# A change to a kernel

A Trainium2 kernel in raw Bass. Each change is traced through the code before it is run; then its result is given, and at the end why.

## The inputs

From the reference program:

~~~python
kernel_name = 'mk_conv_attn_hybrid_d2_conv_nchw384_r4_64b4a9'
~~~

The reference program's inputs, by name, type and shape:

~~~text
x: float32 [32, 96, 28, 28]
L0_conv_gate_w: float32 [96, 4]
L0_conv_gate_b: float32 [4]
L0_conv_w1: float32 [4, 96, 96]
L0_conv_b1: float32 [4, 96]
L0_conv_w2: float32 [4, 96, 96]
L0_conv_b2: float32 [4, 96]
L1_attn_qkv_w: float32 [96, 288]
L1_attn_qkv_b: float32 [288]
L1_attn_proj_w: float32 [96, 96]
L1_attn_proj_b: float32 [96]
L1_attn_lambda_k1: float32 [12, 8]
L1_attn_lambda_v1: float32 [12, 8]
L1_attn_lambda_k2: float32 [12, 8]
L1_attn_lambda_v2: float32 [12, 8]
L1_ffn_W1: float32 [384, 96]
L1_ffn_b1: float32 [384]
L1_ffn_W2: float32 [96, 384]
L1_ffn_b2: float32 [96]
~~~

## The kernel

This version passes the check below. Parts that the changes do not touch are left out, as marked.

~~~python
from contextlib import ExitStack
import numpy as np
import concourse.bass as bass
from concourse import mybir
ALU = mybir.AluOpType
ACT = mybir.ActivationFunctionType
AX = mybir.AxisListType
F32 = mybir.dt.float32
F16 = mybir.dt.float16
BF16 = mybir.dt.bfloat16
I32 = mybir.dt.int32
P = 128
BATCH, C, HW = 32, 96, 784
# ... lines 14 to 17 left out
E = 4
HID = E * C
TILES = HID // P
# ... lines 21 to 23 left out
UNIT = 4
UNITS = BATCH // UNIT
# ... lines 26 to 35 left out
QGROUPS = 5
QB = BATCH // QGROUPS
QIMAGES = QGROUPS * QB
W1_GS = HID // QGROUPS
W2_GS = C // QGROUPS
QMAX = 128.0
Q_EPS = 1e-5
Q_CLIP = float(np.float32(QMAX - Q_EPS))
# ... lines 44 to 49 left out
PARTS = 3
B_ROWS = PARTS * E
(K_ID, K_GAUSS, K_HEAD, K_GROUP, K_OWN, K_EXPERT, K_PART, K_PART96, K_LAST, K_DIFF, K_RANK, K_SEL, K_END) = np.cumsum(
    [0, P, C, C, C, C, (TILES + 1) * E, 2, 2, C + 1, 2 * PAIR_ROWS, SIDE, 2 + E]).tolist()
def shape_constants():
# ... lines 55 to 66 left out
    for n in range(PARTS):
# ... lines 68 to 70 left out
        k[C + n, K_PART96:K_PART96 + 2] = n >= 1, n >= 2
# ... lines 72 to 86 left out
def wait_count(eng, sem, count):
    if isinstance(count, int) and count <= 0:
        return
    eng.wait_ge(sem, count)
# ... lines 91 to 93 left out
def build(nc, x, gate_w, gate_b, w1, b1, w2, b2, qkv_w, qkv_b, proj_w, proj_b,
          lk1, lv1, lk2, lv2, W1, fb1, W2, fb2, consts, out):
    with ExitStack() as ctx:
# ... lines 97 to 102 left out
        S = [ctx.enter_context(nc.psum_tensor(f"slot{k}", [P, 2, 512], F32)) for k in range(4)]
        def one_other(r):
            return (1, 3) if r == 0 else (3, 1)
        def halves(k, rows):
            return S[k][0:rows, :, 0:HALF]
# ... lines 108 to 111 left out
        con = sb("con", [P, K_END])
        ident = con[:, K_ID:K_ID + P]
# ... lines 114 to 118 left out
        w1_hi = sb("w1_hi", [C, HID], F16)
        w1_lo = sb("w1_lo", [C, HID], F16)
# ... lines 121 to 138 left out
        W1b = sb("W1b", [C + PARTS, HID], BF16)
        fb1r = sb("fb1r", [C + PARTS, HID])
        W2_raw = sb("W2_raw", [C, HID])
# ... lines 142 to 146 left out
        part_b = sb("part_b", [P, HID])
        part_h = sb("part_h", [P, HID], BF16)
        part_c = sb("part_c", [P, HID])
# ... lines 150 to 153 left out
        big = sb("big", [C + PARTS, BATCH, 2, HW], F16)
        x_all = big[0:C, :, :, :].rearrange("p b s n -> p (b s n)").bitcast(F32).rearrange(
# ... lines 156 to 161 left out
        ymax = sb("ymax", [P, QIMAGES * TILES])
        y2max = sb("y2max", [C, QIMAGES])
        gn_st = sb("gn_st", [C, 2, UNIT, 2, 6])
        gn_mv = sb("gn_mv", [C, 2, UNIT, 2])
        gn_sq = sb("gn_sq", [C, 2, UNIT])
        gn_nm = sb("gn_nm", [C, UNITS])
        spare = stage[0:C, 5376:5376 + HALF].bitcast(F16)
        gn_nmean = sb("gn_nmean", [C, UNITS, UNIT])
        gn_var = sb("gn_var", [C, UNITS, UNIT])
        gn_eps = sb("gn_eps", [C, 1])
        zg = stage[0:C, 1960:1960 + 2 * UNIT * ZW].rearrange("p (a j w) -> p a j w", a=2, w=ZW)
# ... lines 173 to 178 left out
        seen = sb("seen", [ROWS, 2, GATES])
# ... lines 180 to 209 left out
        t2T = [sb(f"t2T{r}", [C, HW]) for r in range(2)]
# ... lines 211 to 219 left out
        tc_buf = xs
        qv = xn
# ... lines 222 to 236 left out
        bigones_ready = sem("bigones_ready")
# ... lines 238 to 240 left out
        pool_step = sem("pool_step")
# ... lines 242 to 250 left out
        parts_split = sem("parts_split")
# ... lines 252 to 254 left out
        act_moment = sem("act_moment")
        act_mv_ready = sem("act_mv_ready")
# ... lines 257 to 296 left out
        ln_mean = [sem("ln1_mean"), sem("ln2_mean")]
        ln_var = [sem("ln1_var"), sem("ln2_var")]
        ln_rstd = [sem("ln1_rstd"), sem("ln2_rstd")]
# ... lines 300 to 348 left out
        o_stored = [sem(f"o_stored{r}") for r in range(2)]
        block = ctx.enter_context(nc.Block())
        x_bcn = x.rearrange("b c h w -> b c (h w)")
        out_bcn = out.rearrange("b c h w -> b c (h w)")
        FIRST, LAST = 4, BATCH
        N_GATE_PARAMS = 3
        TWO_ONES = float(np.frombuffer(np.array([1.0, 1.0], np.float16).tobytes(), np.float32)[0])
# ... lines 356 to 358 left out
        def _(sp):
            for r in range(2):
                sp.dma_start(x_all[:, 4 * r:4 * r + 4, :],
                             x_bcn[4 * r:4 * r + 4].rearrange("b c n -> c b n")).then_inc(x_loaded[r], 16)
            for u in range(2, UNITS - 1):
                sp.wait_ge(x_loaded[u % 2], 16 * (u // 2))
                sp.dma_start(x_all[:, u * UNIT:(u + 1) * UNIT, :],
                             x_bcn[u * UNIT:(u + 1) * UNIT].rearrange("b c n -> c b n")).then_inc(x_loaded[u % 2], 16)
            for b, before, done in ((BATCH - 4, x_loaded[1], x_loaded[1]), (BATCH - 2, x_loaded[0], x_tail)):
                sp.wait_ge(before, 16 * (UNITS // 2 - (before is x_loaded[1])))
                sp.dma_start(x_all[:, b:b + 2, :], x_bcn[b:b + 2].rearrange("b c n -> c b n")).then_inc(done, 16)
            for r in range(2):
                sp.dma_start(xs[r][:, :], x_bcn[r]).then_inc(xs_loaded[r], 16)
            def step(m, r, load=True):
                i = 2 * m + r
                if load:
                    wait_count(sp, yx_ready, i + 1)
                    sp.dma_start(xs[r][:, :], x_bcn[i + 2]).then_inc(xs_loaded[r], 16)
                if not isinstance(i, int) or i >= 2:
                    sp.wait_ge(t2T_evac, i - 1)
                    sp.dma_start(out_bcn[i - 2], t2T[r][:, :]).then_inc(t2T_stored[r], 16)
            for m in range(FIRST // 2):
                for r in range(2):
                    step(m, r)
            with sp.Fori(FIRST // 2, LAST // 2 - 1) as m:
                for r in range(2):
                    step(m, r)
            for m in (LAST // 2 - 1, LAST // 2):
                for r in range(2):
# ... lines 388 to 407 stand in the diff
            sp.dma_start(t2_tail[:, 0:QB, :],
                         out_bcn[QIMAGES - QB:QIMAGES].rearrange("b c n -> c b n")).then_inc(tail_loaded, 16)
# ... lines 410 to 416 stand in the diff
            for r in range(2):
                sp.wait_ge(tail_stored[r], 16 * (QB // 2))
                sp.wait_ge(o_stored[r], 16 * FINISHED)
        @block.gpsimd
        def _(pool):
            nc.gpsimd.memset(ones_b[:, :], 1.0).then_inc(ones_ready, 1)
            nc.gpsimd.memset(ones_f[:, :], 1.0).then_inc(ones_ready, 1)
            nc.gpsimd.memset(minus_one[:, :], -1.0).then_inc(ones_ready, 1)
            nc.gpsimd.memset(ln_eps[:, :], LN_EPS).then_inc(ones_ready, 1)
            nc.gpsimd.memset(pow_half[:, :], -0.5).then_inc(ones_ready, 1)
            nc.gpsimd.memset(projb[:, :], 0.0).then_inc(ones_ready, 1)
            nc.gpsimd.memset(gn_eps[:, :], GN_EPS).then_inc(ones_ready, 1)
            pool.wait_ge(ones_ready, CONSTS_SET[1] - 2)
# ... lines 430 to 433 left out
            def gn_power(u):
                b0 = u * UNIT
                scale, shift = gn_scale[:, b0:b0 + UNIT], gn_shift[:, b0:b0 + UNIT]
                gwv = gw[:, :].rearrange("p (a e) -> p a e", a=1).to_broadcast([C, UNIT, E])
                def each(v):
                    return v.rearrange("p (n a) -> p n a", a=1).to_broadcast([C, UNIT, E])
                pool.wait_ge(gn_var_ready, u + 1)
                nc.gpsimd.tensor_tensor(scale, gn_var[:, u, :], pow_half[0:C, 0:UNIT],
                                        ALU.pow).then_inc(gn_rstd, 1)
                pool.wait_ge(gn_rstd, u + 1)
                if u >= 2:
                    pool.wait_ge(unit_gated, u - 1)
                nc.gpsimd.tensor_tensor(zg[:, u % 2, :, G_COLS - E:G_COLS], gwv, each(scale),
                                        ALU.mult).then_inc(gn_coef, 1)
                pool.wait_ge(gn_nmean_ready, u + 1)
                nc.gpsimd.tensor_tensor(shift, gn_nmean[:, u, :], scale, ALU.mult).then_inc(gn_shifted, 1)
                pool.wait_ge(gn_shifted, u + 1)
                g, j0 = b0 // GATE, b0 % GATE * E
                nc.gpsimd.tensor_tensor(sg[0:C, g, j0:j0 + UNIT * E].rearrange("p (j e) -> p j e", e=E), gwv,
                                        each(shift), ALU.mult).then_inc(gn_shares, 1)
# ... lines 454 to 458 left out
            def bf16_parts(src, rows, width, masks):
                b, h, c = part_b[rows, 0:width], part_h[rows, 0:width], part_c[rows, 0:width]
                then(nc.gpsimd.tensor_copy(h, src))
                then(nc.gpsimd.tensor_scalar(c, h, masks[:, 0:1], None, ALU.mult))
                then(nc.gpsimd.tensor_tensor(b, src, c, ALU.subtract))
            def bf16_rest(dst, rows, width, masks):
                b, h, c = part_b[rows, 0:width], part_h[rows, 0:width], part_c[rows, 0:width]
                then(nc.gpsimd.tensor_copy(h, b))
                then(nc.gpsimd.tensor_scalar(c, h, masks[:, 1:2], None, ALU.mult))
                then(nc.gpsimd.tensor_tensor(b, b, c, ALU.subtract))
                nc.gpsimd.tensor_copy(dst, b).then_inc(parts_split, 1)
            def xn_rest(r, i):
# ... lines 471 to 494 stand in the diff
                                        ALU.add).then_inc(ln_var[n], 1)
                pool.wait_ge(ln_var[n], b + 1)
                nc.gpsimd.tensor_tensor(ln_rs[n][:, :], ln_ve[n][:, :], pow_half[0:TOK, 0:CHUNKS],
                                        ALU.pow).then_inc(ln_rstd[n], 1)
            def step(m, r, next_=True):
                i = 2 * m + r
                if next_:
                    xn_rest(1 - r, i + 1)
                rstd(0, i)
# ... lines 504 to 509 stand in the diff
                    step(m, r)
            step(LAST // 2 - 1, 0)
            step(LAST // 2 - 1, 1, next_=False)
        @block.scalar
        def _(act):
            def load(dst, src):
                act.dma_start(dst, src).then_inc(params_loaded, 16)
            act.dma_start(con[:, :], consts).then_inc(gate_params, 16)
            act.dma_start(gw[:, :], gate_w).then_inc(gate_params, 16)
            act.dma_start(sg[C:C + 1, :, :].rearrange("p g (j e) -> p (g j) e", e=E),
                          gate_b.rearrange("(a b e) -> a b e", a=1, b=1).to_broadcast(
                              [1, BATCH, E])).then_inc(gate_params, 16)
# ... lines 522 to 524 left out
            for n in range(PARTS):
                load(b2r[n * E:(n + 1) * E, :], b2)
            load(qkvw[0:C, :], qkv_w)
            load(qkvw[C:C + 1, :], qkv_b.rearrange("(a n) -> a n", a=1))
            load(projw[:, :], proj_w)
            for n, l in enumerate((lk1, lv1, lk2, lv2)):
                load(lam[:, n:n + 1], l.rearrange("h (d a) -> (h d) a", a=1))
            load(W1_raw[:, :, :], W1.rearrange("(t p) c -> p t c", p=P))
            load(fb1r[C:C + PARTS, :], fb1.rearrange("(a n) -> a n", a=1).to_broadcast([PARTS, HID]))
            load(W2_raw[:, :], W2)
            load(fb2c[:, :], fb2.rearrange("(c a) -> c a", a=1))
            act.wait_ge(*CONSTS_SET)
            act.dma_start(projb[0:1, :], proj_b.rearrange("(a n) -> a n", a=1)).then_inc(projb_loaded, 16)
            def statistics(u):
                if u < UNITS - 1:
                    act.wait_ge(x_loaded[u % 2], 16 * (u // 2 + 1))
# ... lines 541 to 551 stand in the diff
                                     scale=-float(np.sqrt(HW))).then_inc(act_mv_ready, 1)
            def squares(u):
                act.wait_ge(gn_group, u + 1)
                nc.scalar.activation(gn_sq[:, u % 2, :], S[0][0:C, u % 2, 16:16 + UNIT],
                                     ACT.Square).then_inc(gn_sq_ready, 1)
                act.wait_ge(gn_between, u + 1)
                nc.scalar.activation(gn_var[:, u, :], S[0][0:C, u % 2, 1:2 * UNIT:2], ACT.Identity,
                                     bias=gn_eps[:, :]).then_inc(gn_var_ready, 1)
                nc.scalar.activation(gn_nmean[:, u, :], S[0][0:C, u % 2, 0:2 * UNIT:2], ACT.Copy,
                                     scale=-1.0).then_inc(gn_nmean_ready, 1)
            def logit_rows(g):
                act.wait_ge(lbias_sum, g + 1)
                nc.scalar.copy(lbias[:, g:g + 1], S[0][0:ROWS, 1, 24:25]).then_inc(lbias_ready, 1)
                act.wait_ge(unit_gated, 2 * g + 2)
                act.wait_ge(lbias_ready, g + 1)
                nc.scalar.activation(lrow[g][:, :], S[1][0:ROWS, g % 2, 0:PIECE], ACT.Identity,
                                     bias=lbias[:, g:g + 1]).then_inc(lrow_ready, 1)
            def gate_exps(g, n):
                act.wait_ge(gate_exp_in, 2 * g + n + 1)
                o = (ge[:, :, :], gm[:, 5, :])[n]
                nc.scalar.activation(o, o, ACT.Exp).then_inc(gate_exp, 1)
            def norm_first(i):
                act.wait_ge(gn_shifted, 1)
                nc.scalar.activation(xn[i][:, :], x_all[:, i, :], ACT.Identity, scale=gn_scale[:, i:i + 1],
# ... lines 576 to 614 stand in the diff
                ins = nc.scalar.activation(
# ... lines 616 to 621 stand in the diff
                    wait_count(act, z_ready, 3 * (i - 1))
                    wait_count(act, xn_lo_ready, i - 1)
                else:
                    wait_apart(act, z_ready, 3 * (i - 1), act_passed)
                    wait_apart(act, xn_lo_ready, i - 1, act_passed)
                nc.scalar.activation(xn[r][:, :], xs[r][:, :], ACT.Identity, scale=gn_scale[:, bass.ds(i, 1)],
                                     bias=gn_shift[:, bass.ds(i, 1)]).then_inc(xn_ready, 1)
                wait_apart(act, xn_ready, i + 1, act_passed)
                nc.scalar.copy(xn_hi[r][:, :], xn[r][:, :]).then_inc(xn_hi_ready, 1)
            def channels(dst, k):
                return (dst.rearrange("p (j t) -> p j t", t=TOK),
                        flat(k)[0:C, 0:CHUNKS * P].rearrange("p (j t) -> p j t", t=P)[:, :, 0:TOK])
            def step(m, r, experts=True, attend=True, out_=True, ffn=True, next_=True, between=False):
                i = 2 * m + r
                one, other = one_other(r)
                def relu(t, n):
                    act.wait_ge(z_ready, 3 * i + n + 1)
                    nc.scalar.activation(hT[:, t, :].rearrange("p (a n) -> p a n", a=2),
                                         halves((0, one, 2)[t], P),
                                         ACT.Relu, scale=w1_unit[:, t:t + 1],
                                         bias=b1c[:, t:t + 1]).then_inc(h_ready, 1)
                def exp_kv(q, k, j0, n):
                    act.wait_ge(kv_ready, 2 * (i - 1) + q + 1)
                    nc.scalar.activation(ekv[:, j0:j0 + n, :], chunks(k, n, 256, 2 * C), ACT.Exp,
                                         bias=minus_one[:, :]).then_inc(e_ready, 1)
                if between:
                    for n, t in enumerate((0, 2, 1)):
# ... lines 649 to 654 stand in the diff
                    relu(2, 2)
                if attend:
                    act.wait_ge(x1T_ready, i)
                    nc.scalar.copy(*channels(xh1T[0:C, :], 0)).then_inc(xh1T_ready, 1)
                if out_:
                    act.wait_ge(t2p_ready, i - 1)
                    wait_count(act, t2T_stored[r], 16 * (m - 1))
                    nc.scalar.copy(*channels(t2T[r][:, :], one)).then_inc(t2T_evac, 1)
                if attend:
                    exp_kv(0, other, 0, CH_A)
                    exp_kv(1, 0, CH_A, CHUNKS - CH_A)
                if out_ and ffn:
                    wait_apart(act, x2p_ready, i - 1, act_passed)
                    nc.scalar.copy(*channels(big[0:C, i - 2, 0, :], other)).then_inc(hi_ready, 1)
                if experts and next_:
                    norm_image(m + r, 1 - r, i + 1)
                if between:
                    act.wait_ge(signs_ready, 1)
                    nc.scalar.copy(W2last[:, :], W2b[:, TILES - 1, :])
                    gate_exps(1, 0)
                if attend:
                    act.wait_ge(stp_ready, i)
# ... lines 677 to 683 stand in the diff
            step(0, 0, attend=False, out_=False, between=True, next_=False)
            for i in range(1, FIRST):
                step(i // 2, i % 2, out_=i >= 2)
                if i == 2:
                    gate_exps(1, 1)
            with act.Fori(FIRST // 2, LAST // 2 - 1) as m:
                for r in range(2):
                    step(m, r)
            step(LAST // 2 - 1, 0)
            step(LAST // 2 - 1, 1, next_=False)
            step(LAST // 2, 0, experts=False, ffn=False)
            def gelu_tile(g, b, t):
                wait_count(act, parts_ready, 3 * b + t - 2)
# ... lines 697 to 699 left out
            def gelu_hi(b, t, r):
                wait_apart(act, gelu_ready, 3 * b + t + 1, act_passed)
                if t == 0:
                    wait_count(act, y2_ready, b - 1)
                    if not isinstance(b, int):
# ... lines 705 to 710 left out
            def ffn(g, m, started=False):
                for r in range(2):
# ... lines 713 to 719 left out
                    if not (isinstance(b, int) and b == 0):
# ... lines 721 to 725 left out
            ffn(0, 0, started=True)
            with act.Fori(1, QB // 2) as q:
                ffn(0, q)
            with act.Fori(1, QGROUPS) as g:
                with act.Fori(0, QB // 2) as q:
                    ffn(g, g * (QB // 2) + q)
            y2_out(QIMAGES - 1)
        @block.tensor
        def _(pe):
            mm = nc.tensor.matmul
            def tr(o, i, start=True):
                rows = i.shape[0]
                return mm(o, i, ident[0:rows, 0:rows], start=start, stop=True, is_transpose=True,
# ... lines 739 to 745 stand in the diff
                   gn_mv[:, u % 2, :, :].rearrange("p j k -> p (j k)"),
                   start=True, stop=False, skip_group_check=True).then_inc(gn_group, 1)
            def group_between(u):
                pe.wait_ge(gn_sq_ready, u + 1)
                mm(S[0][0:C, u % 2, 1:2 * UNIT:2], con[0:C, K_GROUP:K_GROUP + C], gn_sq[:, u % 2, :],
                   start=False, stop=True, skip_group_check=True).then_inc(gn_between, 1)
            def gate_unit(u):
                g = u // 2
                pe.wait_ge(gn_coef, u + 1)
                if u % 2 == 0 and g >= 2:
                    pe.wait_ge(seen_ready, g - 1)
                for j in range(UNIT):
                    k = u % 2 * UNIT + j
                    o = G_COLS - E - E * k
                    for p, first in enumerate(PIECES):
                        ins = mm(S[1][p * G_COLS:(p + 1) * G_COLS, g % 2, 0:PIECE],
                                 zg[:, u % 2, j, o:o + G_COLS], x_all[:, u * UNIT + j, first:first + PIECE],
# ... lines 763 to 770 left out
            def pair_differences(g):
                pe.wait_ge(lrow_ready, g + 1)
                for q in range(2):
                    cols = slice(K_DIFF + q * PAIR_ROWS, K_DIFF + (q + 1) * PAIR_ROWS)
                    ins = mm(S[1][0:PAIR_ROWS, g % 2, q * PIECE:(q + 1) * PIECE], con[0:ROWS, cols],
# ... lines 776 to 783 left out
            def logit_tokens(g):
                pe.wait_ge(lrow_ready, 2 * g + 2)
                for b in range(2):
                    for c, o, rows in ((0, 0, 3 * G_COLS), (1, 3 * G_COLS, ROWS)):
                        o += 16 * g + b * 7 * G_COLS
                        ins = tr(S[3][0:TOK, g, o:o + rows], lrow[2 * g + b][0:rows, c * TOK:(c + 1) * TOK],
# ... lines 790 to 827 left out
            tr(S[2][0:C, 1, HID:HID + C + 1], qkvw[:, 0:C])
# ... lines 829 to 833 left out
            mm(S[2][0:C, 0, 400:402], con[0:C, K_HEAD:K_HEAD + C], lam_e[:, 2:4],
# ... lines 835 to 846 left out
            def hidden(t, k, r):
                rows = slice(t * P, (t + 1) * P)
                for n, (w, x_part) in enumerate(((w1_hi, xn_hi[r]), (w1_hi, xn_lo[r]), (w1_lo, xn_hi[r]))):
                    for h in range(2):
                        ins = mm(S[k][:, h, 0:HALF], w[:, rows], x_part[:, h * HALF:(h + 1) * HALF],
# ... lines 852 to 869 left out
                return ins
            def ffn_tile(f, t, k):
                w = W1b[:, t * P:(t + 1) * P]
                for h in range(2):
                    mm(S[k][:, h, 0:HALF], w, big[:, f, 0, h * HALF:(h + 1) * HALF],
                       start=True, stop=False, skip_group_check=True)
                for h in range(2):
                    ins = mm(S[k][:, h, 0:HALF], w[0:C, :], big[0:C, f, 1, h * HALF:(h + 1) * HALF],
                             start=False, stop=True, skip_group_check=True)
                return ins
            def presences():
                pe.wait_ge(present_ready, 1)
                mm(S[3][:, 1, 0:2 * E], ones_f[0:ROWS, :], seen_e[:, :, :].rearrange("p k e -> p (k e)"),
# ... lines 883 to 892 stand in the diff
            def y1_max_spread():
                pe.wait_ge(gdiag_ready, 1)
                mm(S[2][:, 1, 0:QGROUPS], ones_f[0:QGROUPS, :], gdiag[:, :], start=True, stop=True).then_inc(gbc, 1)
            def step(m, r, experts=True, attend=True, out_=True, ffn=True, scales=False):
                nonlocal mixed
                i = 2 * m + r
                one, other = one_other(r)
                def kv(q, k, j0, n):
                    for j in range(n):
                        ins = mm(chunks(k, n, 256, 2 * C)[:, j, :], xh1T[:, (j0 + j) * TOK:(j0 + j + 1) * TOK],
                                 qkvw[:, C:3 * C], start=True, stop=True, skip_group_check=True)
                    ins.then_inc(kv_ready, 1)
                first, second = isinstance(i, int) and i == 0, isinstance(i, int) and i == 1
# ... lines 906 to 938 left out
                def x1_to_channels():
                    pe.wait_ge(xh1_ready, i)
                    if not experts:
                        pe.wait_ge(ymax_done, 3 * QIMAGES)
# ... lines 943 to 973 left out
                if experts:
# ... lines 975 to 977 left out
                    if isinstance(i, int) and i == 0:
                        pe.wait_ge(parts_ready0, 1)
                        mixed = pe.value_load(differ[0:1, 0:1], min_val=0, max_val=1)
                    with pe.If(mixed):
                        mix(0, 0, r, False, 0, CH_A)
                        mix(0, 0, r, False, CH_A, CHUNKS - CH_A).then_inc(d_ready, 1)
                        pe.wait_ge(t1_ready, i + 1)
                if attend:
                    pe.wait_ge(f_ready, 2 * i)
                    if out_:
                        pe.wait_ge(t2T_evac, i - 1)
                    for j in range(CHUNKS):
                        ins = mm(S[one][0:C, 0, 0:C], fkv[:, j, 0:C], fkv[:, j, C:2 * C],
                                 start=j == 0, stop=j == CHUNKS - 1)
                    ins.then_inc(a_ready, 1)
# ... lines 993 to 998 stand in the diff
                if attend:
                    pe.wait_ge(am_ready, i)
                    mm(S[one][0:C, 1, 0:C + 1], Am[:, :], wqT[:, :], start=True, stop=True).then_inc(stp_ready, 1)
                    mm(S[one][0:C + 1, 0, 0:C], con[0:C, K_LAST:K_LAST + C + 1], projb[:, :],
                       start=True, stop=False)
                if out_ and ffn:
                    pe.wait_ge(t1_ready, i + 1)
                    ffn_tile(i - 2, 1, 2).then_inc(y_ready, 1)
                if scales:
                    pe.wait_ge(s1_ready, 1)
                    ffn_tile(0, 0, 0).then_inc(y1_ready, 1)
                if attend:
# ... lines 1011 to 1037 left out
            def ffn_down(b, r):
                if isinstance(b, int) and b == 0:
# ... lines 1040 to 1074 left out
            g = QGROUPS - 1
            ffn_pair(g * (QB // 2), scale=g - 1)
            ffn_pair(g * (QB // 2) + 1)
            ffn_pair(g * (QB // 2) + 2, last=True)
            group_scale_1(g)
            group_scale_2(g)
        @block.vector
        def _(dve):
            V = nc.vector
            links = [0]
            def link(ins):
                links[0] += 1
                ins.then_inc(setup_dve, 1)
# ... lines 1088 to 1094 stand in the diff
                        dve.wait_ge(x_tail, 16)
                    for h in range(2):
                        ins = V.bn_stats(gn_st[:, u % 2, j, h, :],
                                         x_all[:, u * UNIT + j, h * HALF:(h + 1) * HALF])
# ... lines 1099 to 1105 stand in the diff
                dve.wait_ge(diff_ready, g + 1)
                wait_count(dve, rank_ready, g)
                V.tensor_scalar(geq[:, :, :].rearrange("p q n -> p (q n)"), S[1][0:PAIR_ROWS, g % 2, 0:2 * PIECE], 0.0, None,
                                ALU.is_ge).then_inc(geq_ready, 1)
            def ranks_seen(g):
                wait_count(dve, seen_ready, g)
                dve.wait_ge(rank_ready, g + 1)
                for k in range(2):
                    ins = V.tensor_scalar(hit[:, k, :], S[1][0:ROWS, g % 2, 0:PIECE], con[0:ROWS, K_SEL + k:K_SEL + k + 1],
                                          None, ALU.is_equal, ALU.max, accum_out=seen[:, k, g:g + 1])
                ins.then_inc(seen_ready, 1)
            w_links = [0]
            def wlink(ins):
# ... lines 1119 to 1149 left out
            bn_unit(0)
            bn_unit(1)
            V.tensor_copy(rank_w[:, :], con[0:PAIR_ROWS, K_RANK:K_RANK + SIDE])
            bn_unit(2)
            bn_unit(3, pairs_compared)
            dve.wait_ge(params_loaded, 16 * N_PARAMS)
            link(V.tensor_reduce(w1_max[:, :], w1_raw[:, :, :], AX.X, ALU.max, apply_absolute_value=True))
            link(V.tensor_scalar(w1_max[:, :], w1_max[:, :], W1_TINY, None, ALU.max))
            link(V.tensor_scalar(w1_unit[:, :].bitcast(I32), w1_max[:, :].bitcast(I32), F32_EXPONENT, None,
                                 ALU.bitwise_and))
            V.reciprocal(w1_inv[:, :], w1_unit[:, :]).then_inc(w1_inverse, 1)
            V.tensor_tensor(lam_e[:, 2:4], lam[:, 0:4:2], lam[:, 1:4:2], ALU.mult).then_inc(lam_prod, 1)
            bn_unit(4, ranks_seen)
            dve.wait_ge(setup_T, 1)
            V.tensor_reduce(wsum[0:C, 0, :], S[3][0:C, 0, 0:QGROUPS * W1_GS].rearrange("p (g n) -> p g n", n=W1_GS),
                            AX.X, ALU.add)
# ... lines 1166 to 1174 stand in the diff
                            ALU.mult).then_inc(wmean_ready, 1)
            bn_unit(6, ranks_seen)
            bn_unit(7, pairs_compared)
            ranks_seen(2)
            V.memset(W1b[0:C, QGROUPS * W1_GS:HID], 0.0)
            V.memset(W2b[:, :, QGROUPS * W2_GS:C], 0.0)
            V.tensor_scalar(qkvw[C:C + 1, C:3 * C], qkvw[C:C + 1, C:3 * C], 1.0, None, ALU.add)
            link(V.tensor_tensor(lam_e[:, 2:3], lam_e[:, 0:1], lam_e[:, 1:2], ALU.subtract))
            link(V.tensor_scalar(lam_e[:, 3:4], lam_e[:, 2:3], LAMBDA_INIT, None, ALU.add))
            link(V.tensor_scalar(lam_e[:, 2:3], lam_e[:, 3:4], -1.0, 1.0, ALU.mult, ALU.add))
            V.tensor_scalar(gauss[:, :], con[0:C, K_GAUSS:K_GAUSS + C], lam_e[:, 2:3], None,
                            ALU.mult).then_inc(fold_in, 1)
            first_weights_in(0)
            first_shares(0)
            pairs_compared(3)
            ranks_seen(3)
            dve.wait_ge(seen_ready, GATES)
            link(V.tensor_reduce(seen_any[:, :], seen[:, :, :], AX.X, ALU.max))
            V.tensor_tensor(seen_e[:, :, :], seen_any[:, :].rearrange("p (k a) -> p k a", a=1).to_broadcast([ROWS, 2, E]),
                            con[0:ROWS, K_SEL + 2:K_SEL + 2 + E].rearrange("p (a e) -> p a e", a=1).to_broadcast(
                                [ROWS, 2, E]), ALU.mult).then_inc(present_ready, 1)
            first_weights(0)
            dve.wait_ge(counts_ready, 1)
            link(V.tensor_scalar(flags[:, :, :].rearrange("p k e -> p (k e)"), S[3][:, 1, 0:2 * E], 1.0, None, ALU.min))
            link(V.tensor_tensor(flags[:, 0, :], flags[:, 0, :], flags[:, 1, :], ALU.subtract))
            expert = con[:, K_EXPERT:K_EXPERT + (TILES + 1) * E].rearrange("p (t e) -> p t e", e=E)
            for v in range(2):
                fl = flags[:, v, :].rearrange("p (a e) -> p a e", a=1).to_broadcast([P, TILES + 1, E])
                ins = V.tensor_tensor(flag_tmp[:, v, :, :], expert, fl, ALU.mult)
            link(ins)
# ... lines 1205 to 1211 stand in the diff
                return V.tensor_tensor(w2s[:, v, :, :], w2T[:, :, :],
                                       row_flag[:, v, 0:TILES].rearrange("p (t a) -> p t a", a=1).to_broadcast(
                                           [P, TILES, C]), ALU.mult)
            flagged(1).then_inc(conv_ready, 1)
            flagged(0).then_inc(parts_ready0, 1)
            dve.wait_ge(w0_ready, 1)
            first_weights_in(1)
            dve.wait_ge(conv_ready, 1)
            mixed = dve.value_load(differ[0:1, 0:1], min_val=0, max_val=1)
            def mask_a(i, k):
                dve.wait_ge(a_ready, i)
                V.tensor_tensor(Am[:, :], S[k][0:C, 0, 0:C], gauss[:, :], ALU.mult).then_inc(am_ready, 1)
            def chunk_stats(src, chunks_):
# ... lines 1225 to 1233 left out
            def apply(n, src, dst, b, done):
                dve.wait_ge(ln_rstd[n], b + 1)
# ... lines 1236 to 1243 left out
            def y1_max():
                dve.wait_ge(ymax_done, 3 * QIMAGES)
# ... lines 1246 to 1256 left out
            def step(m, r, experts=True, attend=True, out_=True, ffn=True, scales=False):
# ... lines 1258 to 1264 left out
                first_part, rest = slice(0, CH_A), slice(CH_A, CHUNKS)
# ... lines 1266 to 1286 left out
                if out_ and ffn:
                    dve.wait_ge(hi_ready, f + 1)
                    V.tensor_tensor(big[0:C, f, 1, :].rearrange("p (j t) -> p j t", t=TOK),
                                    flat(other)[0:C, 0:CHUNKS * P].rearrange("p (j t) -> p j t", t=P)[:, :, 0:TOK],
                                    big[0:C, f, 0, :].rearrange("p (j t) -> p j t", t=TOK),
# ... lines 1292 to 1311 left out
                if experts:
                    stats(0, t1[r], 1 if isinstance(i, int) and i == 0 else 2 * i, CH_A)
# ... lines 1314 to 1322 left out
                if attend and not (isinstance(i, int) and i - 1 >= QIMAGES):
# ... lines 1324 to 1338 left out
            def split(m, r):
                b = 2 * m + r
                for t in range(SPLIT):
                    dve.wait_ge(hi_parts, SPLIT * b + t + 1)
                    V.scalar_tensor_tensor(h_lo[r][:, t, :], gel[:, t, :], Q_CLIP, h_hi[r][:, t, :],
                                           ALU.min, ALU.subtract).then_inc(parts_ready, 1)
                dve.wait_ge(gelu_ready, 3 * b + 3)
                V.tensor_scalar(h_last[r][:, :], gel[:, 2, :], Q_CLIP, None, ALU.min).then_inc(parts_ready, 1)
# ... lines 1347 to 1352 left out
                V.tensor_reduce(gmax2[:, :], y2max[:, bass.ds(g * QB, QB)], AX.X, ALU.max).then_inc(g2_ready, 1)
            def group_scale(g):
                dve.wait_ge(g2T, g + 1)
                V.tensor_reduce(g2one[:, :], S[3][0:1, 0, 400:400 + C], AX.X, ALU.max).then_inc(g2one_ready, 1)
                dve.wait_ge(g2bc, g + 1)
                V.tensor_scalar(s2e[:, :], S[3][0:C, 1, 400:401], Q_EPS, 1.0 / QMAX,
                                ALU.add, ALU.mult).then_inc(s2e_ready, 1)
                dve.wait_ge(s2e_ready, g + 1)
                V.reciprocal(s2[:, bass.ds(g, 1)], s2e[:, :]).then_inc(s2_ready, 1)
            def clipped(g, m, r):
                b = 2 * m + r
                dve.wait_ge(s2_ready, g + 1)
                V.tensor_scalar(qv[r][:, :], y2_all[:, b, :], s2[:, bass.ds(g, 1)], Q_CLIP,
# ... lines 1366 to 1372 stand in the diff
                    split(m, r)
                    if scale and r == 1:
                        group_scale(g - 1)
                    if not (first and r == 0):
                        y2_absmax(2 * m + r - 1)
                    if scale and r == 0:
                        group_max(g - 1)
                    if g is not None:
                        for n in ((), (0, 1))[r] if scale else (r,):
                            clipped(g - 1, m - QB // 2, n)
            ffn_pair(0, first=True)
            with dve.Fori(1, QB // 2) as q:
                ffn_pair(q)
# ... lines 1386 to 1392 left out
            y2_absmax(QIMAGES - 1)
# ... lines 1394 to 1397 left out
            for j in range(QB):
                y2 = y2_all[:, QIMAGES - QB + j, :]
                V.tensor_scalar(y2, y2, s2[:, QGROUPS - 1:QGROUPS], Q_CLIP, ALU.mult, ALU.min).then_inc(tail_clip, 1)
                dve.wait_ge(tail_clip, j + 1)
                V.scalar_tensor_tensor(t2_tail[:, j, :], y2, -Q_CLIP, t2_tail[:, j, :],
# ... lines 1403 to 1423 left out
~~~

## The check

Each version is built for the chip and then run in the instruction-level simulator with its race detector on. The run must end, and the outputs must be finite and agree with the reference within bounds. A version can fail by a data race, a semaphore race, a deadlock, NaN or inf, wrong values, a read of memory that it has not written, or a refusal by the build. The simulator fills memory that was never written with NaN and refuses most reads of bytes that still belong to an earlier tile.

## Change 1, to the kernel above

~~~diff
--- before.py
+++ after.py
@@ -388,20 +388,18 @@
                     step(m, r, load=False)
             for r in range(2):
                 sp.wait_ge(t2T_stored[r], 16 * (BATCH // 2))
-            def load_c(b, m, r):
-                wait_count(sp, o_stored[r], 16 * m)
+            def load_c(b, r):
                 sp.dma_start(tc_buf[r][:, :], out_bcn[b]).then_inc(tc_loaded[r], 16)
-            def store_c(b, m, r):
+            def store_c(b, r):
                 sp.wait_ge(o_ready, b + 1)
-                sp.dma_start(out_bcn[b], tc_buf[r][:, :]).then_inc(o_stored[r], 16)
+                sp.dma_start(out_bcn[b], t2T[r][:, :]).then_inc(o_stored[r], 16)
             for r in range(2):
                 sp.dma_start(tc_buf[r][:, :], out_bcn[r]).then_inc(tc_loaded[r], 16)
             FINISHED = (QIMAGES - QB) // 2
             def pair_c(m):
                 for r in range(2):
-                    store_c(2 * m + r, m, r)
-                for r in range(2):
-                    load_c(2 * m + 2 + r, m + 1, r)
+                    store_c(2 * m + r, r)
+                    load_c(2 * m + 2 + r, r)
             with sp.Fori(0, QB // 2) as m:
                 pair_c(m)
             sp.wait_ge(qv_ready, QB)
@@ -410,7 +408,7 @@
             with sp.Fori(QB // 2, FINISHED - 1) as m:
                 pair_c(m)
             for r in range(2):
-                store_c(2 * (FINISHED - 1) + r, FINISHED - 1, r)
+                store_c(2 * (FINISHED - 1) + r, r)
             for j in range(QB):
                 sp.wait_ge(tail_ready, j + 1)
                 sp.dma_start(out_bcn[QIMAGES - QB + j], t2_tail[:, j, :]).then_inc(tail_stored[j % 2], 16)
@@ -471,24 +469,27 @@
                 pool.wait_ge(xn_hi_ready, i + 1)
                 nc.gpsimd.tensor_tensor(xn_lo[r][:, :], xn[r][:, :], xn_hi[r][:, :],
                                         ALU.subtract).then_inc(xn_lo_ready, 1)
-            for u in range(3):
+            for u in range(4):
                 gn_power(u)
-                nc.gpsimd.memset(big[C:C + PARTS, u * QIMAGES // 3:(u + 1) * QIMAGES // 3, 0, :].bitcast(F32),
-                                 TWO_ONES).then_inc(bigones_ready, 1)
-            xn_rest(0, 0)
-            gn_power(3)
+                if u == 2:
+                    xn_rest(0, 0)
             pool.wait_ge(params_loaded, 16 * N_PARAMS)
-            rows = slice(C, C + PARTS)
-            bf16_parts(fb1r[rows, :], rows, HID, con[rows, K_PART96:K_PART96 + 2])
             gn_power(4)
-            bf16_rest(W1b[rows, :], rows, HID, con[rows, K_PART96:K_PART96 + 2])
-            xn_rest(1, 1)
             gn_power(5)
             rows = slice(0, B_ROWS)
             bf16_parts(b2r[:, :], rows, C, con[rows, K_PART:K_PART + 2])
+            gn_power(6)
             bf16_rest(b2_parts[:, :], rows, C, con[rows, K_PART:K_PART + 2])
-            gn_power(6)
             gn_power(7)
+            rows = slice(C, C + PARTS)
+            bf16_parts(fb1r[rows, :], rows, HID, con[rows, K_PART96:K_PART96 + 2])
+            bf16_rest(W1b[rows, :], rows, HID, con[rows, K_PART96:K_PART96 + 2])
+            def ones_rows(n):
+                nc.gpsimd.memset(big[C:C + PARTS, n * QIMAGES // 3:(n + 1) * QIMAGES // 3, 0, :].bitcast(F32),
+                                 TWO_ONES).then_inc(bigones_ready, 1)
+            xn_rest(1, 1)
+            ones_rows(0)
+            ones_rows(1)
             def rstd(n, b):
                 pool.wait_ge(ln_mean[n], b + 1)
                 nc.gpsimd.tensor_tensor(ln_ve[n][:, :], ln_mv[n][:, :, 1], ln_eps[:, :],
@@ -504,6 +505,7 @@
                 if not isinstance(i, int) or 0 < i <= QIMAGES:
                     rstd(1, i - 1)
             step(0, 0, next_=False)
+            ones_rows(2)
             step(0, 1)
             with pool.Fori(1, LAST // 2 - 1) as m:
                 for r in range(2):
@@ -541,11 +543,11 @@
                 else:
                     act.wait_ge(x_tail, 16)
                 image = x_all[:, u * UNIT + UNIT - 1, :]
-                wait_count(act, act_moment, 2 * u)
+                wait_count(act, act_moment, 2 * (u - 1))
                 nc.scalar.activation(spare, image, ACT.Identity, scale=-1.0 / (HW * np.sqrt(HW)),
                                      accum_out=gn_nm[:, u:u + 1]).then_inc(act_moment, 1)
                 wait_count(act, gn_group, u - 1)
-                act.wait_ge(act_moment, 2 * u + 1)
+                act.wait_ge(act_moment, 2 * u - 1)
                 nc.scalar.activation(spare, image, ACT.Square, scale=1.0 / np.sqrt(HW), bias=gn_nm[:, u:u + 1],
                                      accum_out=gn_mv[:, u % 2, UNIT - 1, 1:2]).then_inc(act_moment, 1)
                 nc.scalar.activation(gn_mv[:, u % 2, UNIT - 1, 0:1], gn_nm[:, u:u + 1], ACT.Copy,
@@ -576,39 +578,37 @@
                                      bias=gn_shift[:, i:i + 1]).then_inc(xn_ready, 1)
                 act.wait_ge(xn_ready, i + 1)
                 nc.scalar.copy(xn_hi[i][:, :], xn[i][:, :]).then_inc(xn_hi_ready, 1)
-            statistics(0)
             squares(0)
             statistics(1)
             squares(1)
+            statistics(2)
             logit_rows(0)
-            statistics(2)
             squares(2)
+            statistics(3)
             norm_first(0)
-            statistics(3)
             squares(3)
+            statistics(4)
             logit_rows(1)
             act.wait_ge(params_loaded, 16 * N_PARAMS)
             act.wait_ge(w1_inverse, 1)
             for t in range(TILES):
                 ins = nc.scalar.activation(w1_raw[:, t, :], w1_raw[:, t, :], ACT.Copy, scale=w1_inv[:, t:t + 1])
             ins.then_inc(w1_scaled, 1)
-            norm_first(1)
+            squares(4)
+            statistics(5)
             act.wait_ge(setup_T, 1)
             nc.scalar.activation(lam_e[:, 0:2], S[2][0:C, 0, 400:402], ACT.Exp)
             nc.scalar.copy(w1_hi[:, :], S[2][0:C, 0, 0:HID]).then_inc(w1_hi_ready, 1)
             nc.scalar.activation(wqT[:, :], S[2][0:C, 1, HID:HID + C + 1], ACT.Copy, scale=float(HD) ** -0.5)
             nc.scalar.copy(w2T[:, :, :], S[2][:, 1, 0:TILES * C].rearrange("p (t c) -> p t c", c=C)).then_inc(
                 setup_copied, 1)
-            statistics(4)
-            squares(4)
-            statistics(5)
             squares(5)
+            statistics(6)
             logit_rows(2)
             act.wait_ge(wmean_ready, 1)
             for g in range(QGROUPS):
                 cols = slice(g * W1_GS, (g + 1) * W1_GS)
                 nc.scalar.activation(W1b[0:C, cols], S[3][0:C, 0, cols], ACT.Sign, bias=wmean[0:C, 0, g:g + 1])
-            statistics(6)
             squares(6)
             for g in range(QGROUPS):
                 cols = slice(g * W2_GS, (g + 1) * W2_GS)
@@ -616,6 +616,7 @@
                     W2b[:, :, cols], S[3][:, 1, 0:TILES * C].rearrange("p (t c) -> p t c", c=C)[:, :, cols],
                     ACT.Sign, bias=wmean[:, 1, g:g + 1])
             ins.then_inc(signs_ready, 1)
+            statistics(7)
             def norm_image(m, r, i):
                 act.wait_ge(xs_loaded[r], 16 * (m + 1))
                 if isinstance(i, int):
@@ -649,6 +650,7 @@
                         relu(t, n)
                         if n == 0:
                             gate_exps(0, 1)
+                            norm_first(1)
                 elif experts:
                     relu(0, 0)
                     relu(1, 1)
@@ -677,7 +679,6 @@
                     nc.scalar.copy(St[:, :], S[one][0:C, 1, 0:C + 1]).then_inc(st_ready, 1)
                     act.wait_ge(rp_ready, i)
                     nc.scalar.copy(R[:, :], S[one][0:C + 1, 0, 0:C]).then_inc(r_ready, 1)
-            statistics(7)
             squares(7)
             gate_exps(0, 0)
             logit_rows(3)
@@ -739,7 +740,7 @@
                           skip_group_check=True)
             def group_stats(u):
                 pe.wait_ge(gn_mv_ready, u + 1)
-                pe.wait_ge(act_mv_ready, u + 1)
+                wait_count(pe, act_mv_ready, u)
                 mm(S[0][0:C, u % 2, 16:16 + UNIT], con[0:C, K_OWN:K_OWN + C], gn_mv[:, u % 2, :, 0],
                    start=True, stop=True, skip_group_check=True)
                 mm(S[0][0:C, u % 2, 0:2 * UNIT], con[0:C, K_GROUP:K_GROUP + C],
@@ -883,10 +884,9 @@
                    start=True, stop=True, skip_group_check=True).then_inc(counts_ready, 1)
             def weights_flagged():
                 pe.wait_ge(fold_in, 1)
-                pe.wait_ge(parts_split, 2)
+                pe.wait_ge(parts_split, 1)
                 pe.wait_ge(projb_loaded, 16)
                 pe.wait_ge(conv_ready, 1)
-                pe.wait_ge(bigones_ready, 3)
             def y1_max_row():
                 pe.wait_ge(gmax_ready, 1)
                 tr(S[2][0:QGROUPS, 0, 0:P], gmax1[:, :]).then_inc(gmaxT, 1)
@@ -993,6 +993,9 @@
                 if scales:
                     y1_max_spread()
                 if out_ and ffn:
+                    if isinstance(i, int) and i == 2:
+                        pe.wait_ge(parts_split, 2)
+                        pe.wait_ge(bigones_ready, 3)
                     pe.wait_ge(hi_ready, i - 1)
                     pe.wait_ge(lo_ready, i - 1)
                     ffn_tile(i - 2, 0, 0).then_inc(y_ready, 1)
@@ -1088,7 +1091,7 @@
                 dve.wait_ge(setup_dve, links[0])
             def bn_unit(u, between=None):
                 dve.wait_ge(x_loaded[u % 2], 16 * (u // 2 + 1))
-                for j in range(UNIT - 1):
+                for j in range(UNIT - (u > 0)):
                     if j == UNIT // 2 and between is not None:
                         between(u // 2 - (2 if between is ranks_seen else 1))
                     if u == UNITS - 1 and j == UNIT - 2:
@@ -1099,7 +1102,7 @@
                 ins.then_inc(bn_ready, 1)
                 wait_count(dve, gn_group, u - 1)
                 dve.wait_ge(bn_ready, u + 1)
-                for j in range(UNIT - 1):
+                for j in range(UNIT - (u > 0)):
                     ins = V.bn_aggr(gn_mv[:, u % 2, j, :], gn_st[:, u % 2, j, :, :].rearrange("p h k -> p (h k)"))
                 ins.then_inc(gn_mv_ready, 1)
             def pairs_compared(g):
@@ -1166,9 +1169,9 @@
             V.tensor_reduce(wsum[:, 1, :], S[3][:, 1, 0:TILES * C].rearrange("p (t c) -> p t c", c=C)[
                 :, :, 0:QGROUPS * W2_GS].rearrange("p t (g n) -> p g t n", n=W2_GS),
                             AX.XY, ALU.add).then_inc(wsum_ready, 1)
+            bn_unit(5, pairs_compared)
             dve.wait_ge(w1_hi_ready, 1)
             V.tensor_tensor(w1_lo[:, :], S[2][0:C, 0, 0:HID], w1_hi[:, :], ALU.subtract).then_inc(setup_copied, 1)
-            bn_unit(5, pairs_compared)
             dve.wait_ge(wmean_sum, 1)
             V.tensor_scalar(wmean[0:C, 0, :], S[3][0:C, 0, 400:400 + QGROUPS], -1.0 / (W1_GS * C), None, ALU.mult)
             V.tensor_scalar(wmean[:, 1, :], S[3][:, 1, 400:400 + QGROUPS], -1.0 / (W2_GS * HID), None,
@@ -1205,7 +1208,7 @@
             V.tensor_reduce(differ_f[:, :], flags[0:1, 0, :], AX.X, ALU.max, apply_absolute_value=True)
             link(V.tensor_reduce(row_flag[:, :, :], flag_tmp[:, :, :, :], AX.X, ALU.add))
             V.tensor_copy(differ[:, :], differ_f[:, :]).then_inc(flags_ready, 1)
-            dve.wait_ge(parts_split, 2)
+            dve.wait_ge(parts_split, 1)
             def flagged(v):
                 V.tensor_scalar(bias2_parts[:, v, :], b2_parts[:, :], row_flag[0:B_ROWS, v, TILES:TILES + 1],
                                 None, ALU.mult)
@@ -1366,7 +1369,8 @@
                                 ALU.mult, ALU.min).then_inc(qv_ready, 1)
                 dve.wait_ge(qv_ready, b + 1)
                 dve.wait_ge(tc_loaded[r], 16 * (m + 1))
-                V.scalar_tensor_tensor(tc_buf[r][:, :], qv[r][:, :], -Q_CLIP, tc_buf[r][:, :],
+                wait_count(dve, o_stored[r], 16 * m)
+                V.scalar_tensor_tensor(t2T[r][:, :], qv[r][:, :], -Q_CLIP, tc_buf[r][:, :],
                                        ALU.max, ALU.add).then_inc(o_ready, 1)
             def ffn_pair(m, g=None, scale=False, first=False):
                 for r in range(2):
~~~

### Trace

1. The hunks in order.
- SP tail: `load_c` loses its `o_stored` wait, `store_c` reads `t2T[r]` instead of `tc_buf[r]`, and `pair_c` interleaves store and load per r.
- Pool setup: the b2 split moves before the fb1 split, so the two `parts_split` increments swap meaning. The ones memsets into `big[C:C+PARTS]` move later, and `xn_rest(1, 1)` comes after `gn_power(7)`.
- ACT `statistics`: the `act_moment` counts shift by one unit, `statistics(0)` is removed, the calls are reordered, and `norm_first(1)` moves into `step(0, 0, between=True)`.
- PE: the `act_mv_ready` wait becomes u. `weights_flagged` waits `parts_split` 1. The waits `parts_split` 2 and `bigones_ready` 3 move to i == 2.
- DVE: `bn_unit(0)` covers 4 images, `bn_unit(5)` moves before the `w1_lo` subtraction, the `parts_split` wait is 1, and `clipped` writes `t2T[r]` after a wait on `o_stored[r]`.

2. Tail buffers. QB = 6, QIMAGES = 30, FINISHED = 12. `clipped` for b = 2m+r reads `tc_buf[r]`, writes `t2T[r]` and increments `o_ready`. Can `load_c` overwrite `tc_buf[r]` under that read? It follows `store_c(2m+r, r)` on SP, which holds `sp.wait_ge(o_ready, b + 1)`, so the reader of image b is complete. Can DVE overwrite `t2T[r]` under the store? `wait_count(dve, o_stored[r], 16 * m)` covers stores 0..m-1 of that r. For m = 0 the last readers are the `t2T_stored` DMAs. SP waits `t2T_stored[r] >= 16*16` before the first `tc_loaded` DMA, and DVE waits `tc_loaded[r] >= 16`. That chain closes it and also orders ACT's last `t2T` write.

3. Tail semaphores. Load m+1 on `tc_loaded[r]` issues after `o_ready >= 2m+r+1`, which follows DVE's wait for 16(m+1); one DMA is in flight per semaphore. Store m follows `clipped(m)`, which waited `o_stored[r] >= 16m`. Stores run for m = 0..11, giving 192 = 16*FINISHED. Loads reach image 23 (m = 10, r = 1). The DRAM rows of load b+2 and store b differ.

4. Moment counts. With u = 1..7, `statistics(u)` starts after 2(u-1) increments: u = 1 skips the first wait, then waits 1; u = 2 waits 2, then 3; u = 7 waits 12, then 13. `act_mv_ready` reaches u after `statistics(u)`, which matches `wait_count(pe, act_mv_ready, u)`. For u = 0 DVE writes `gn_st[:, 0, 3]` (shape has UNIT entries) and `gn_mv[:, 0, 3, :]`, and `gn_mv_ready` 1 covers it. ACT rewrites that entry in `statistics(2)` after `gn_group >= 1`. Scaling: `gn_nm` = -mean/sqrt(HW), times -sqrt(HW) gives the mean, and the Square sum gives the variance, the same pair as `bn_aggr` writes for j < 3.

5. Does `statistics(u+1)` before `logit_rows` stall? `statistics(2)` needs the x load and `gn_group >= 1`, the latter earlier than `squares(1)`. `statistics(4)` needs `gn_group >= 3`; `squares(3)` already waited for 4. No cycle arises. `squares(4)` needs `gn_group` 5 before ACT's `setup_T` wait, and DVE's `bn_unit(4)` stands before its own `setup_T` wait. The PE setup order is in lines 790 to 846, which are left out.

6. DVE `bn_unit(5)` before the `w1_hi_ready` wait. It needs `gn_group >= 4` and `diff_ready >= 2` (`pairs_compared(1)`), the latter from `logit_rows(1)`, which precedes the `w1_hi` copy on ACT. `squares(5)` needs `bn_unit(5)`, now earlier. S[2] stays guarded by `setup_copied`, still incremented by the subtraction itself.

7. `parts_split`. Increment 1 is now `b2_parts`, which DVE's `flagged` reads after waiting 1. Increment 2 is `W1b[C:C+PARTS]`, first read by `ffn_tile(0, 0, 0)` at i = 2 after the new waits; 2 lies below `FIRST` and is an int. `bigones_ready` reaches 3 after Pool `step(0, 0)`, which needs only LN statistics of image 0, so no cycle. The scratch `part_b`, `part_h`, `part_c` use rows 0:12 and 96:99, which are disjoint. ACT's writes `big[0:C, i-2, 0, :]` lie on other partitions than the memsets.

8. Pool order before the loop. `gn_power(6)` and `gn_power(7)` now precede `xn_rest(1, 1)`, which waits `xn_hi_ready >= 2` from `norm_first(1)`. That call now follows ACT's first `relu` of image 0, which waits `z_ready >= 1`. PE's `hidden` for image 0 needs `xn_lo_ready >= 1`, given by `xn_rest(0, 0)` at u == 2. `weights_flagged` needs `parts_split` 1, given before `gn_power(7)`. Pool `rstd(0, 0)` comes after `xn_rest(1, 1)`, and ACT reaches `norm_first(1)` without `ln_rstd`. It passes `gate_exps(0, 1)`, needing `gate_exp_in >= 2`; its producer is left out, and `first_shares(0)` stands in DVE setup. No cycle shows in the printed lines.

9. Who reads x_all image 1, and who overwrites it? `norm_first(1)` reads `x_all[:, 1, :]`, which aliases `big[0:C, 1, :, :]`. ACT writes `big[0:C, 1, 0, :]` at i = 3, after waits on `x2p_ready`. Between them `norm_first` holds `act.wait_ge(xn_ready, 2)`, so the read is complete. DVE's write of `big[0:C, 1, 1, :]` waits `hi_ready >= 2`, downstream of the same point. `gn_scale[:, 1]` and `gn_shift[:, 1]` are covered by `gn_shifted >= 1`. `xn[1]` and `xn_hi[1]` get their first write here, and their readers wait on `xn_hi_ready` and `xn_lo_ready`. `norm_image` for i = 2 waits `xn_lo_ready >= 1`, an unambiguous count from one in-order producer.

10. Neighbours on ACT. `squares(4)` and `statistics(5)` now stand before the `setup_T` block. `spare` aliases `stage[0:C, 5376:...]`; its writes keep their `act_moment` chain. `statistics(7)` moves only past the definitions of `norm_image`, `channels` and `step`, so its place in the stream is unchanged. `statistics(6)` now runs before `logit_rows(2)` and `wmean_ready`; other tenants of `stage` are declared in lines left out. `gn_mv[:, 0, 3]` in `statistics(6)` waits `gn_group >= 5`, after the PE read for u = 4.

11. PSUM neighbours. `squares(u)` reads S[0] bank u%2 and `logit_rows` reads bank 1 of S[0], column 24. With `statistics(u+1)` earlier, PE `group_stats(2)` writes bank 0 while `logit_rows(0)` reads bank 1, and `group_stats(3)` on bank 1 waits `act_mv_ready >= 3`. That increment comes from `statistics(3)`, issued after `logit_rows(0)`, which itself waits `lbias_ready`. `logit_rows(1)` follows `statistics(4)` (bank 0 next), and `logit_rows(2)` follows `statistics(6)` (bank 0 next). `squares(1)` reads of bank 1 finish before `statistics(3)` completes its waits chain through Pool and `lbias_sum`; no conflict appears.

12. Weighing. No fault follows from the printed lines: the counts agree, and the moved waits guard their first readers. The riskiest new access is DVE's write into `t2T[r]` and SP's unguarded-looking reload of `tc_buf[r]`, closed by `wait_count(dve, o_stored[r], 16 * m)`, the `t2T_stored` to `tc_loaded` chain and `sp.wait_ge(o_ready, b + 1)`. The remaining risk is a cycle or race through the PE setup lines that are left out. The version is expected to pass.

Verdict before the run: it passes the check (chance of passing: 66 in 100).

### Result

The version failed with a data race.

~~~text
RaceCondition: Serialization hazard (Pool instruction with Q7 core 0 reading SBUF partitions 96-111 then Pool instruction with Q7 core 6 reading SBUF partitions 96-111): the earlier instruction is Pool instruction #61 and engine Pool is only synchronized with Pool instructions through #60 when the current instruction issues; two Q7 cores both reading, or both writing, the same 16 SBUF partitions at the same time can corrupt data and hang the Pool engine (seen on trn2 hardware). Make the Pool engine wait for the earlier instruction's completion before it issues the current one.
Earlier instruction:
I-345 :  PL TensorCopy wait:S[pool_step]>=12 out=[dt.bfloat16@W1b_set+36864:[[384, 3], [1, 384]]] in=[dt.float32@part_b_set+36864:[[384, 3], [1, 384]]]  update:S[parts_split]++1
Current instruction:
I-351 :  PL TensorTensor wait:S[ln1_mean]>=1 out=[dt.float32@ln_ve0_set:[[7, 112], [1, 7]]] in=[dt.float32@ln_mv0_set+1:[[14, 112], [2, 7]], dt.float32@ln_eps_set:[[7, 112], [1, 7]]] op=AluOpType.add  update:S[ln1_var]++1
~~~

## Trying a fix

The earlier instruction copies `part_b` into `W1b` at partitions 96-98. Its operands start at 96, so core 0 reads group 96-111. The current one is the first add of `rstd(0, 0)` over 112 partitions, where core 6 reads that group. Pool's last wait, `pool_step` 12, covers only #60. Moving the fb1 split behind `gn_power(7)` removed the Pool self-waits that followed it; `xn_rest(1, 1)` adds none. The same slip stands at the moved memsets: `ones_rows(0)` and `ones_rows(1)` write 96-98 with core 0 before `rstd(0, 0)`, and `ones_rows(2)` lies unguarded between the power of `rstd(0, 0)` and `rstd(0, 1)`. A repair must make Pool wait for completion at each change between these core mappings; waits there keep the new order.

~~~diff
--- before.py
+++ after.py
@@ -491,4 +491,6 @@
             ones_rows(0)
             ones_rows(1)
+            pool.wait_ge(parts_split, 2)
+            pool.wait_ge(bigones_ready, 2)
             def rstd(n, b):
                 pool.wait_ge(ln_mean[n], b + 1)
@@ -506,5 +508,7 @@
                     rstd(1, i - 1)
             step(0, 0, next_=False)
+            pool.wait_ge(ln_rstd[0], 1)
             ones_rows(2)
+            pool.wait_ge(bigones_ready, 3)
             step(0, 1)
             with pool.Fori(1, LAST // 2 - 1) as m:
~~~

Every new wait counts increments of Pool instructions already issued: two splits, two memsets, one power, then the third memset. None can wait on another engine's later work, and each next increment follows its wait, so no cycle or semaphore race is added. Both core 0 to core 6 changes and the one back are closed. The main risk is a second fault hidden behind the first, in the reordered `stage` tenants or the rewritten tail, which partly rest on left-out lines. Chance of passing: 80 in 100.

The patched version passed the check.

The run confirms that the added waits clear this fault; the patched version was not run on a chip. Waiting for completion cures it. "Pool's last wait, `pool_step` 12" is inexact: `xn_hi_ready` and `ln_mean[0]` are waited on later; it is the last on Pool's own semaphores. No run tested the `bigones_ready` and `ln_rstd[0]` waits alone. Given up is the overlap of Pool instructions across those points.

## Why change 1 failed

The rule comes from the message: two Q7 cores must not both read, or both write, the same 16 partitions at once. In the passing kernel `gn_power(5)` followed the copy and waited on Pool's own `gn_rstd`, and DVE waited `parts_split` 2.

The Trainium skill, "GPSIMD Engine Reference", says consecutive Pool instructions are no barrier between cores. Whether the two cores meet depends on timing, and this version was not run on a chip.

The trace in hindsight. Steps 7 and 8 reached the lines and asked other questions. Step 7 followed `parts_split` to its readers on PE and DVE and closed with "ACT's writes `big[0:C, i-2, 0, :]` lie on other partitions than the memsets". Step 8 ended with "No cycle shows in the printed lines". Both left open whether Pool instructions on different tensors need an order among themselves.

No step listed Pool's waits on its own semaphores after the moved block. Step 7 noted that DVE now waits for increment 1 alone, but did not ask what DVE's old wait for 2 had ordered for Pool. The overlap could be derived: `0:CHUNKS * P` fits a slot of 1024 columns, so CHUNKS ≤ 8 and TOK ≥ 784 / 8 = 98 rows, past partition 96.

Step 12's "No fault follows from the printed lines" is false. The counts of steps 2 to 6 hold. The trace named no fault at all.

To carry over. Count the Q7 cores from each operand's start partition. Where two Pool instructions both read, or both write, one group of 16 partitions with different cores, check that Pool waits between them for the completion of the earlier one, even where the tensors differ. A wait for a Pool compute instruction issued after the earlier one serves as well, as `gn_rstd` did in the passing kernel. When a change moves a Pool instruction, list the Pool self-waits that followed it in its old place.
